# A change to a kernel

A Trainium2 kernel in raw Bass. Each change is traced through the code before it is run; then its result is given, and at the end why.

## The inputs

From the reference program:

~~~python
kernel_name = 'mk_decoder_preln_d1_seqx_r4_f9f6ab'
~~~

The reference program's inputs, by name, type and shape:

~~~text
x: float32 [8, 256, 256]
ctx_1024: float32 [8, 256, 256]
L0_attn_Wq: float32 [256, 256]
L0_attn_bq: float32 [256]
L0_attn_Wk: float32 [256, 256]
L0_attn_bk: float32 [256]
L0_attn_Wv: float32 [256, 256]
L0_attn_bv: float32 [256]
L0_attn_Wo: float32 [256, 256]
L0_attn_bo: float32 [256]
L0_xattn_Wq: float32 [256, 256]
L0_xattn_Wk: float32 [256, 256]
L0_xattn_Wv: float32 [256, 256]
L0_xattn_Wfc: float32 [256, 256]
L0_ffn_gamma: float32 [256]
L0_ffn_beta: float32 [256]
L0_ffn_Wg: float32 [8, 256]
L0_ffn_W1: float32 [8, 256, 1024]
L0_ffn_b1: float32 [8, 1024]
L0_ffn_W2: float32 [8, 1024, 256]
L0_ffn_b2: float32 [8, 256]
~~~

## The kernel

This version passes the check below. Parts that the changes do not touch are left out, as marked.

~~~python
import concourse.bass as bass
from concourse import mybir
from contextlib import ExitStack
import math
NTOK = 2048
D = 256
F = 1024
E = 8
NI = 16
G = 256
NT = 23
NA = 2 * NT
# ... lines 13 to 19 stand in the diff
_at = 0
for _name, _n in (("ident", 128), ("lower", 128), ("ones", 128), ("block", 128), ("head", 8),
                  ("iotas", 128), ("tri", 64), ("thr", 64), ("tok1", 16), ("smi", 8),
                  ("iotae", 8), ("iotaj", NX), ("colj", 2 * NX), ("pidx", 1), ("m01", 2), ("spare", NA)):
# ... lines 24 to 26 left out
def decoder_layer(nc, x, ctx_in, ctxT, aw, ab, awo, xw, xwqT, xfc, ff, gb, wg, consts, out):
# ... lines 28 to 36 left out
    P = 128
    with ExitStack() as top:
        phase = ExitStack()
        top.enter_context(phase)
        def sem(name):
            return top.enter_context(nc.semaphore(name))
        def sb(name, shape, dt=fp32, where=top):
            return where.enter_context(nc.sbuf_tensor(name, shape, dt))
        banks = [top.enter_context(nc.psum_tensor(f"bank{i}", [P, 512], fp32)) for i in range(8)]
# ... lines 46 to 52 left out
        idxg = sb("idxg", [P, NA], i32)
# ... lines 54 to 70 left out
        pb = sb("pb", [P, 2, 2], i32)
        ohA = [sb(f"ohA{k}", [P, 4, 128], fp16) for k in range(2)]
        ohB = [sb(f"ohB{k}", [P, 4, 128], fp16) for k in range(2)]
# ... lines 74 to 80 stand in the diff
        etmp = sb("etmp", [P, E])
        pair = sb("pair", [P, 1])
# ... lines 83 to 89 stand in the diff
        ssum = sb("ssum", [P, 2])
        rcp = sb("rcp", [P, 2])
# ... lines 92 to 98 left out
        def const(name):
            a, b = CONSTS[name]
            return cs[:, a:b]
        ident = const("ident")
# ... lines 103 to 170 left out
        def lies_over(first, behind, n=0):
# ... lines 172 to 178 left out
        xg = [sb("xg0", [P, 2, DG])]
# ... lines 180 to 184 left out
        xg.append(sb("xg1", [P, 2, DG]))
# ... lines 186 to 189 left out
        xf = sb("xf", [P, 2, 256])
# ... lines 191 to 193 left out
        hf = sb("hf", [P, 8, 256])
        hh0 = sb("hh0", [P, 8, 256], f32r)
        xh0 = sb("xh0", [P, 2, 256], f32r)
        xl0 = sb("xl0", [P, 2, 256], f32r)
# ... lines 198 to 205 stand in the diff
            v = t[:, a:a + n]
            return v.rearrange("p (a b) -> p a b", a=shape[0]) if len(shape) == 2 else v
        sel = part(small, 0, NX, 2)
        gx = part(small, 32, 2, E)
# ... lines 210 to 218 stand in the diff
        nx = part(more, 64, 2, E)
        pb_ = part(more, 80, E)
        u_ = part(more, 88, E)
        te = part(more, 96, 2, NX)
# ... lines 223 to 229 stand in the diff
        yb1 = sb("yb1", [P, 2, D])
        w1r, w1h, w1l = [w1r0, w1r1], [w1h0, w1h1], [w1l0, w1l1]
        w2r, w2h, w2l = [w2r0, w2r1], [w2h0, w2h1], [w2l0, w2l1]
        xh, xl, hh, hl, yb = [xh0, xh1], [xl0, xl1], [hh0, hh1], [hl0, hl1], [yb0, yb1]
        d_x = [sem(f"d_x{b}") for b in range(NB)]
        d_c = [sem(f"d_c{k}") for k in range(3)]
        d_ct = [sem(f"d_ct{k}") for k in range(3)]
        d_cs, d_cs2, d_aw, d_gb, d_ab, d_xw, d_wo, d_fc, d_xq, d_wg, d_sp = (
            sem(f"d_{n}") for n in ("cs", "cs2", "aw", "gb", "ab", "xw", "wo", "fc", "xq", "wg", "sp"))
        d_b = [sem(f"d_b{k}") for k in range(2)]
        d_n = [sem(f"d_n{k}") for k in range(3)]
        d_w1 = [sem(f"d_w1{k}") for k in range(2)]
        d_w2 = [sem(f"d_w2{k}") for k in range(2)]
        d_bs = [sem(f"d_bs{k}") for k in range(3)]
        d_g = [sem(f"d_g{n}") for n in range(RING)]
        d_s = sem("d_s")
        c_pool, c_one, c_awh, c_awl, c_xkh, c_xkl, c_qh, c_ql, c_bias = (
            sem(n) for n in ("c_pool", "c_one", "c_awh", "c_awl", "c_xkh", "c_xkl", "c_qh", "c_ql", "c_bias"))
        POOL_ZERO, POOL_EPS, POOL_ONE, POOL_VA, POOL_ALL, POOL_ROUTE = 1, 2, 3, 5, 10, 15
        p_xT, p_q, p_kv, p_aT, p_x1, p_x2T, p_c1, p_KV, p_at, p_kvc, p_m, p_s7, p_xnT, p_lg, p_rk, p_iv = (
            sem(f"p_{n}") for n in ("xT", "q", "kv", "aT", "x1", "x2T", "c1", "KV", "at", "kvc", "m", "s7", "xnT", "lg", "rk", "iv"))
        a_xTh, a_tq, a_tk, a_va, a_aT, a_x2Th, a_sqk, a_vsb, a_sq7, a_qmh, a_xnT, a_cTh, a_kvc, a_fcs, a_es, a_base, a_xln = (
            sem(f"a_{n}") for n in ("xTh", "tq", "tk", "va", "aT", "x2Th", "sqk", "vsb", "sq7", "qmh", "xnT", "cTh", "kvc", "fcs", "es", "base", "xln"))
        v_st, v_mv0, v_mv1, v_mv2, v_xTl, v_phq, v_phk, v_kvb, v_rn, v_rr, v_at, v_x1, v_x2l = (
            sem(f"v_{n}") for n in ("st", "mv0", "mv1", "mv2", "xTl", "phq", "phk", "kvb", "rn", "rr", "at", "x1", "x2l"))
        v_x2Tl, v_wkv, v_qml, v_x2, v_xn, v_inv, v_cnt, v_nm = (
            sem(f"v_{n}") for n in ("x2Tl", "wkv", "qml", "x2", "xn", "inv", "cnt", "nm"))
# ... lines 257 to 264 stand in the diff
            return ap.unsqueeze(1).to_broadcast([P, n, ap.shape[1]])
        def fl(a):
            return a[:, :, :].rearrange("p k i -> p (k i)")
        R = {n: i + 1 for i, n in enumerate(("mx0", "mx1", "ix0", "ix1", "M"))}
        W = {n: i + 1 for i, n in enumerate(("pos", "pq", "pb", "ohA", "ohB"))}
        Q = {n: i + 1 for i, n in enumerate(("ng", "t", "u", "SM"))}
        H = {n: i + 1 for i, n in enumerate(("ds", "de", "den", "rd", "gt", "gM", "G"))}
# ... lines 272 to 278 stand in the diff
        def rex(b, name):
            return len(X_) * (b - NB + 2) + X_[name]
# ... lines 281 to 289 left out
        inv_p = banks[7][:, 128:256]
# ... lines 291 to 314 left out
        def sync(e):
# ... lines 316 to 335 left out
            def load_w1(t):
# ... lines 337 to 342 left out
                if t >= 2:
                    e.wait_ge(m_w1l, 2 * (t - 1))
                if t < NE:
                    e.wait_ge(r_e, ry(t, "tei"))
                    regs[t] = e.value_load(tei[0:1, t:t + 1], min_val=0, max_val=E - 1)
                if t == NE + E:
                    e.wait_ge(r_x, RX["tei"])
# ... lines 350 to 355 stand in the diff
            def load_w2(t):
                k = t % 2
                if t == 0:
                    e.wait_ge(v_x1, 6)
                    e.wait_ge(a_xln, 12)
# ... lines 361 to 370 stand in the diff
                e.dma_start(out[b * 256:(b + 1) * 256, :].rearrange("(i p) d -> p i d", p=P),
                            base[b % 2][:, :, 0:D]).then_inc(d_b[b % 2], 16)
            def write_rows(b):
                e.wait_ge(r_h, rh(b, "G"))
                e.dma_start(xn_d[b * 256:(b + 1) * 256, :].rearrange("(i p) d -> p i d", p=P),
                            xn0[b % 3][:, :, :]).then_inc(d_n[b % 3], 16)
# ... lines 377 to 394 left out
            for s in range(NB):
# ... lines 396 to 398 left out
                    load_ctx(s + 1)
                if s >= 3:
# ... lines 401 to 422 stand in the diff
                k = b % 2
                if b == 0:
                    e.wait_ge(c_awl, 1)
                e.wait_ge(v_xTl, b + 1)
                for m in range(2):
                    c = slice(m * 128, (m + 1) * 128)
# ... lines 429 to 448 left out
            def rank(b):
# ... lines 450 to 461 left out
            def invert(b):
                e.wait_ge(r_w, rw(b, "ohB"))
                if b >= 1:
                    e.wait_ge(v_inv, b)
                for n in range(4):
                    last = e.matmul(inv_p, ohB[b % 2][:, n, :], ohA[b % 2][:, n, :], start=n == 0, stop=n == 3)
                last.then_inc(p_iv, 1)
# ... lines 469 to 471 left out
            def gate_logits(b):
# ... lines 473 to 484 left out
            def attended(b):
                e.wait_ge(v_at, 2 * b + 2)
                transposes(e, at_s[b % 2], banks[0]).then_inc(p_aT, 1)
            def projected(b):
# ... lines 489 to 505 left out
                                        fcs[k][:, j, :], start=j == 0, stop=j == 1)
# ... lines 507 to 512 stand in the diff
                transposes(e, x2l[b % 2], banks[0]).then_inc(p_x2T, 1)
            def crossed(s):
# ... lines 515 to 519 left out
                for i in range(2):
                    c = slice(i * 128, (i + 1) * 128)
# ... lines 522 to 535 left out
            def second(b):
                k = b % 2
                if b == 0:
                    e.wait_ge(c_ql, 2)
                e.wait_ge(v_qml, b + 1)
                e.wait_ge(v_x2Tl, b + 1)
                for i in range(2):
                    c = slice(i * 128, (i + 1) * 128)
                    three(e, banks[bank7(b) + i][:, :], lambda t: x2T_h[k][:, t, c], lambda t: x2T_l[k][:, t, c],
                          lambda t: qm_h[k][:, t, :], lambda t: qm_l[k][:, t, :], 2, True).then_inc(p_s7, 1)
# ... lines 546 to 563 left out
            for s in range(NB):
                if s >= 1:
                    attended(s - 1)
# ... lines 567 to 570 left out
                if s >= 2:
                    xpose_n(s - 2)
# ... lines 573 to 575 left out
                if s >= 2:
# ... lines 577 to 583 stand in the diff
                    second(s - 1)
                attention(s)
                if s >= 2:
                    rank(s - 2)
            def inverse():
                e.wait_ge(r_x, RX["inv"])
                count(NB - 1)
                e.transpose(invT_p, inv[:, :], ident).then_inc(r_invT, 1)
            def select():
                e.wait_ge(r_x, RX["sel"])
                e.matmul(sel_p.rearrange("p (j i) -> p j i", i=2), invT, sel, start=True, stop=True).then_inc(r_sel, 1)
            def xpose(t):
                e.wait_ge(d_g[t % RING], 32 * (t // RING + 1))
                if t == 0:
                    e.wait_ge(v_wkv, 2 * NB)
                    e.wait_ge(a_vsb, 2 * NB)
# ... lines 600 to 605 stand in the diff
                k = t % 2
                if q == 0:
                    e.wait_ge(m_w1l, 2 * t + 2)
                    e.wait_ge(m_xl, t + 1)
# ... lines 610 to 612 left out
                if t == 0 and q == 3:
                    e.wait_ge(m_hf, 2)
                if t == 1 and q == 1:
                    e.wait_ge(m_hf, 8)
# ... lines 617 to 619 left out
                if t >= 2:
                    e.wait_ge(m_hf, 8 * (t - 1) + 2 * q + 2)
                for m in range(2):
                    c = slice((2 * q + m) * 128, (2 * q + m + 1) * 128)
                    last = three(e, banks[bank1(t, q)][:, m * 256:(m + 1) * 256],
                                 lambda j: w1h[k][:, :].rearrange("p (j n) -> p j n", j=2)[:, j, c],
                                 lambda j: w1l[k][:, :].rearrange("p (j n) -> p j n", j=2)[:, j, c],
                                 lambda j: xh[k][:, j, :], lambda j: xl[k][:, j, :], 2, True)
                last.then_inc(m_l1, 1)
# ... lines 629 to 638 stand in the diff
                c = slice(i * 128, (i + 1) * 128)
# ... lines 640 to 684 stand in the diff
            e.dma_start(cs[:, 0:128], consts[:, 0:128]).then_inc(d_cs, 16)
# ... lines 686 to 689 left out
            e.dma_start(out[NTOK:NROW, :].rearrange("(p r) (c d) -> p (r c) d", p=P, d=64),
                        zero[:, :].unsqueeze(1).to_broadcast([P, 8, 64])).then_inc(d_sp, 16)
            def w1_high(t, c):
# ... lines 693 to 703 left out
            def w2_high(t, c):
                k = t % 2
                e.wait_ge(d_w2[k], 16 * (t // 2 + 1))
                if t == 1:
                    e.wait_ge(p_at, 2 * NB)
                if t >= 2:
                    e.wait_ge(m_l2, 2 * (t - 1))
                s = slice(c * 1024, c * 1024 + 1024)
                e.activation(w2h[k][:, s], w2r[k][:, s], ACT.Copy).then_inc(m_w2h, 1)
            def exponents(b):
                k = b % 2
                e.wait_ge(r_g, rg(b, "ng"))
                if b >= 1:
                    e.wait_ge(r_h, rh(b - 1, "gt"))
                for i in range(2):
                    e.activation(es[:, i, :], mx[k][:, i, :], ACT.Exp, bias=ng[k][:, i:i + 1],
                                 accum_out=ssum[:, i:i + 1]).then_inc(a_es, 1)
# ... lines 721 to 725 left out
            def residual(b):
                n = b % 2
                e.wait_ge(g_rb, b + 1)
                if b >= 2:
                    e.wait_ge(d_b[n], 16 * (b // 2))
                for i in range(2):
                    e.activation(base[n][:, i, 0:D], x2[n][:, i, :], ACT.Identity, bias=rb[n][:, 4 + i:5 + i],
                                 scale=rb[n][:, i:i + 1]).then_inc(a_base, 1)
# ... lines 734 to 742 left out
            def attended(b):
# ... lines 744 to 794 left out
            def xn_affine(b):
                if b == 0:
                    e.wait_ge(d_gb, 16)
                    e.wait_ge(d_sp, 16)
                e.wait_ge(p_xnT, b + 1)
                if b >= 2:
                    e.wait_ge(p_lg, b - 1)
                for j in range(2):
                    e.activation(xnT[b % 2][:, j, :], banks[4][:, j * 256:(j + 1) * 256], ACT.Identity,
                                 bias=beta(j), scale=gamma(j)).then_inc(a_xnT, 1)
# ... lines 805 to 866 left out
            def x_affine(t):
                e.wait_ge(m_xp, t + 1)
                if t >= 1:
                    e.wait_ge(m_xl, t)
                for j in range(2):
                    e.activation(xf[:, j, :], bank_x(t)[:, j * 256:(j + 1) * 256], ACT.Identity,
                                 bias=beta(j), scale=gamma(j)).then_inc(m_xf, 1)
            def gelu(t, q):
                k = t % 2
                e.wait_ge(m_l1, 4 * t + q + 1)
# ... lines 877 to 880 left out
                if q % 2 == 0 and t >= 1:
                    e.wait_ge(m_hl, 2 * (t - 1) + q // 2 + 1)
                for m in range(2):
                    j = 2 * q + m
                    e.activation(hf[:, j, :], banks[bank1(t, q)][:, m * 256:(m + 1) * 256], ACT.Gelu_apprx_tanh,
                                 bias=bs_[t % 3][:, j:j + 1]).then_inc(m_hf, 1)
                if q % 2:
                    e.wait_ge(m_hf, 8 * t + 2 * q + 2)
                    if t >= 2 and q == 1:
                        e.wait_ge(m_l2, 2 * (t - 1))
# ... lines 891 to 923 stand in the diff
                    if q >= 2:
                        w2_high(t, q - 2)
# ... lines 926 to 932 stand in the diff
            e.tensor_copy(one_r[:, :], one_f).then_inc(c_one, 1)
# ... lines 934 to 953 left out
            def route_a(b):
# ... lines 955 to 970 left out
                e.tensor_tensor(M[b % 3][:, :, :, :], const("iotae").unsqueeze(1).unsqueeze(1).to_broadcast([P, 2, 2, E]),
                                ix[k][:, :, 0:2].rearrange("p i k -> p k i").unsqueeze(3).to_broadcast([P, 2, 2, E]),
                                ALU.is_equal).then_inc(r_v, 1)
            def own_rank(b):
                k = b % 2
                e.wait_ge(p_rk, b + 1)
                e.tensor_tensor(pe_[k][:, :, :, :], M[b % 3][:, :, :, :], rk_p.unsqueeze(1).to_broadcast([P, 2, 2, E]),
                                ALU.mult).then_inc(r_p, 1)
            def route_b(b):
# ... lines 980 to 991 left out
                e.tensor_tensor(ohA[k][:, :, :], rep(iob[:, :], 4), bc(fl(pq), 128), ALU.is_equal).then_inc(r_w, 1)
                e.wait_ge(r_w, rw(b, "pb"))
                for n in range(4):
                    last = e.tensor_scalar(ohB[k][:, n, :], iob[:, :], fl(pb)[:, n:n + 1], tki[:, 2 * b + n % 2:2 * b + n % 2 + 1],
                                           ALU.is_equal, ALU.mult)
                last.then_inc(r_w, 1)
            def add_inverse(b):
                e.wait_ge(p_iv, b + 1)
                if b == 0:
                    e.tensor_copy(inv[:, :], inv_p).then_inc(v_inv, 1)
                else:
# ... lines 1003 to 1012 stand in the diff
                e.max_index(eix[:, :], emx[:, :], eu[:, :]).then_inc(r_e, 1)
                e.wait_ge(r_e, ry(t, "ix"))
                e.tensor_tensor(te1[:, t, :], const("iotae"), eix[:, 0:1].to_broadcast([P, E]), ALU.is_equal).then_inc(r_e, 1)
                e.tensor_copy(tei[:, t:t + 1], eix[:, 0:1]).then_inc(r_e, 1)
                e.wait_ge(r_e, ry(t, "oh"))
                e.tensor_tensor(etmp[:, :], te1[:, t, :], pr[:, :], ALU.mult).then_inc(r_e, 1)
                e.wait_ge(r_e, ry(t, "tmp"))
                e.tensor_reduce(pair[:, :], etmp[:, :], X, ALU.add).then_inc(r_e, 1)
                e.wait_ge(r_e, ry(t, "pair"))
                e.scalar_tensor_tensor(w, rep(const("iotas")[:, 0:64], 2), pair[:, 0:1],
                                       inv[:, :].rearrange("p (c i) -> p i c", i=2), ALU.is_equal, ALU.mult).then_inc(r_e, 1)
                e.wait_ge(r_e, ry(t, "selt"))
                e.tensor_reduce(ered[:, :], w, X, ALU.add).then_inc(r_e, 1)
                e.wait_ge(r_e, ry(t, "red"))
                e.tensor_scalar(idxg[:, 2 * t:2 * t + 2], ered[:, :], 1.0, None, ALU.subtract).then_inc(r_e, 1)
                e.tensor_tensor(pr[:, :], pr[:, :], te1[:, t, :], ALU.add).then_inc(r_e, 1)
            def keep_count(t):
                e.wait_ge(r_cnt, t + 1)
                e.tensor_copy(cntS[:, t, :], cnt_p).then_inc(v_cnt, 1)
            def w1_low(t, c):
                k = t % 2
                e.wait_ge(m_w1h, 2 * t + c + 1)
                if t == 0:
                    e.wait_ge(a_xln, 4)
                    e.wait_ge(c_ql, 2)
                s = slice(c * 1024, c * 1024 + 1024)
                e.tensor_tensor(w1l[k][:, s], w1r[k][:, s], w1h[k][:, s].bitcast(fp32), ALU.subtract).then_inc(m_w1l, 1)
# ... lines 1040 to 1060 left out
            def second(b):
# ... lines 1062 to 1082 left out
            def first(b):
                k = b % 2
                e.wait_ge(p_x1, b + 1)
                if b >= 2:
                    e.wait_ge(g_xc, b - 1)
                e.tensor_tensor(x1[k][:, :, :], xin[:, 2 * b:2 * b + 2, :],
                                banks[2][:, :].rearrange("p (i n) -> p i n", i=2), ALU.add).then_inc(v_x1, 1)
                e.wait_ge(v_x1, b + 1)
                stats(lambda i: x1[k][:, i, :], 1, k, v_mv1)
            def normed(b):
                e.wait_ge(g_rs, RS["xn", b])
                if b >= 3:
                    e.wait_ge(p_xnT, b - 2)
                    e.wait_ge(d_n[b % 3], 16 * (b // 3))
                for i in range(2):
                    e.tensor_scalar(xn0[b % 3][:, i, 0:D], x2[b % 2][:, i, :], mv[2][b % 2][:, i, 0:1],
                                    rs[4][b % 2][:, 6 + i:7 + i], ALU.subtract, ALU.mult).then_inc(v_xn, 1)
# ... lines 1100 to 1153 left out
            for s in range(NB):
# ... lines 1155 to 1172 left out
                if s >= 3:
                    route_b(s - 3)
# ... lines 1175 to 1177 left out
                if s == NB - 1:
                    w1_low(0, 0)
                    w1_low(0, 1)
                block_kv(s)
                if s >= 3:
# ... lines 1183 to 1204 stand in the diff
            def first_targets():
                c = slice(2 * NE, 2 * NE + 2 * E)
                e.scalar_tensor_tensor(vs[:, c], iv, 0.0, const("spare")[:, c], ALU.is_equal, ALU.mult).then_inc(r_x, 1)
                e.wait_ge(r_x, RX["vs0"])
                e.scalar_tensor_tensor(idxs[:, c], iv, 1.0, vs[:, c], ALU.subtract, ALU.add).then_inc(r_x, 1)
                e.tensor_tensor(inv[:, :], inv[:, :], inv_p, ALU.add).then_inc(r_x, 1)
            def more_tiles():
                e.wait_ge(r_invT, 1)
                e.wait_ge(r_cnt, NE + 1)
                e.tensor_copy(invT, invT_p).then_inc(r_x, 1)
                e.scalar_tensor_tensor(u_, pr[:, :], -256.0, cnt_p, ALU.mult, ALU.add).then_inc(r_x, 1)
                e.wait_ge(r_x, RX["u"])
                e.tensor_tensor(c64, bc(u_, E), const("thr").rearrange("p (e c) -> p e c", c=E), ALU.is_gt).then_inc(r_x, 1)
                e.wait_ge(r_x, RX["c64"])
                e.tensor_reduce(nx[:, 0, :], c64, X, ALU.add).then_inc(r_x, 1)
                e.wait_ge(r_x, RX["nx0"])
                e.tensor_tensor(c64, rep(nx[:, 0, :], E), const("tri").rearrange("p (a c) -> p a c", c=E),
                                ALU.mult).then_inc(r_x, 1)
                e.wait_ge(r_x, RX["c64b"])
                e.tensor_reduce(nx[:, 1, :], c64, X, ALU.add).then_inc(r_x, 1)
                e.wait_ge(r_x, RX["nx1"])
                e.tensor_tensor(pb_, pr[:, :], nx[:, 1, :], ALU.subtract).then_inc(r_x, 1)
                e.tensor_tensor(tg, rep(nx[:, 1, :], NX), bc(const("iotaj"), E), ALU.is_le).then_inc(r_x, 1)
                e.wait_ge(r_x, RX["tg"])
                e.tensor_reduce(te[:, 0, :], tg, X, ALU.add).then_inc(r_x, 1)
                e.wait_ge(r_x, RX["te0"])
                e.tensor_scalar(tei[:, NE:NE + NX], te[:, 0, :], 1.0, None, ALU.subtract).then_inc(r_x, 1)
                e.wait_ge(r_x, RX["tei"])
                e.tensor_tensor(te1[:, NE:NE + NX, :], rep(const("iotae"), NX), bc(tei[:, NE:NE + NX], E), ALU.is_equal).then_inc(r_x, 1)
# ... lines 1234 to 1249 left out
            def w2_low(t, c):
                k = t % 2
                e.wait_ge(m_w2h, 2 * t + c + 1)
                s = slice(c * 1024, c * 1024 + 1024)
                e.tensor_tensor(w2l[k][:, s], w2r[k][:, s], w2h[k][:, s].bitcast(fp32), ALU.subtract).then_inc(m_w2l, 1)
            def x_split(t):
                k = t % 2
                e.wait_ge(m_xf, 2 * t + 2)
                if t >= 2:
                    e.wait_ge(m_l1, 4 * (t - 1))
                e.tensor_copy(xh[k][:, :, :], xf[:, :, :]).then_inc(m_xh, 1)
                e.wait_ge(m_xh, t + 1)
                e.tensor_tensor(xl[k][:, :, :], xf[:, :, :], xh[k][:, :, :].bitcast(fp32), ALU.subtract).then_inc(m_xl, 1)
            def h_low(t, c):
                k = t % 2
                e.wait_ge(m_hh, 2 * t + c + 1)
                s = slice(4 * c, 4 * c + 4)
                e.tensor_tensor(hl[k][:, s, :], hf[:, s, :], hh[k][:, s, :].bitcast(fp32), ALU.subtract).then_inc(m_hl, 1)
            def weigh(t, i):
# ... lines 1269 to 1271 left out
                if NE <= t < NE + E:
                    g = row[:, i, D + t - NE:D + t - NE + 1]
                else:
                    g = gs[:, i:i + 1]
                    if i == 0:
                        a = t if t < NE else t - E
                        e.wait_ge(d_g[t % RING], 32 * (t // RING + 1))
                        e.tensor_tensor(gx, row[:, :, D:DG], rep(te1[:, a, :], 2), ALU.mult).then_inc(m_gx, 1)
                        e.wait_ge(m_gx, 2 * a + 1)
                        e.tensor_reduce(gs, gx, X, ALU.add).then_inc(m_gx, 1)
                        e.wait_ge(m_gx, 2 * a + 2)
                e.wait_ge(m_l2, n + 1)
                e.tensor_tensor(ya[:, i, :], banks[5 + i][:, 0:D], bs_[t % 3][:, 8:8 + D], ALU.add).then_inc(m_ya, 1)
                e.wait_ge(m_ya, n + 1)
# ... lines 1286 to 1330 stand in the diff
                if t < NT:
                    h_low(t, 0)
                if t + 1 < NT:
                    x_split(t + 1)
                if t < NT:
# ... lines 1336 to 1344 stand in the diff
        RS = {}
        _n = 0
        for _s in range(-1, NB):
            for _b, _which, _ops in ((_s - 2, "xn", 2), (_s - 2, "y3", 2), (_s - 1, "ln1", 2), (_s + 1, "ln", 4),
                                     (_s, "k", 2), (_s - 1, "q", 2)):
# ... lines 1350 to 1356 stand in the diff
            e.memset(zero[:, :], 0.0).then_inc(c_pool, 1)
            e.memset(eps[:, 0:1], -0.5).then_inc(c_pool, 1)
# ... lines 1359 to 1366 left out
            e.tensor_scalar(nbq[:, :], gbT[:, :, 2], -1.0, None, ALU.mult).then_inc(c_pool, 1)
            e.wait_ge(c_pool, POOL_EPS)
            def power(r, a, b, c, at):
                e.wait_ge(g_rs, at)
                e.tensor_tensor(r[:, b:c], r[:, a:b], eps[:, 0:1].to_broadcast([P, c - b]), ALU.pow).then_inc(g_rs, 1)
# ... lines 1372 to 1383 left out
            def ranks(b):
                k = b % 2
                e.wait_ge(r_v, rv(b, "M"))
                e.tensor_scalar(ng[k][:, :], mx[k][:, :, 0], -1.0, None, ALU.mult).then_inc(r_g, 1)
                e.tensor_tensor(smt[:, :, :], M[b % 3][:, 0, :, :], M[b % 3][:, 1, :, :], ALU.add).then_inc(r_g, 1)
                e.wait_ge(r_g, rg(b, "t"))
                e.tensor_tensor(smu[:, :], smt[:, 0, :], smt[:, 1, :], ALU.add).then_inc(r_g, 1)
                e.wait_ge(r_g, rg(b, "u"))
                if b >= 1:
                    e.wait_ge(p_rk, b)
                e.tensor_tensor(SM[(b + 1) % 2][:, :], SM[k][:, :], smu[:, :], ALU.add).then_inc(r_g, 1)
            def residual_scale(b):
                r4 = rs[4][b % 2]
                e.tensor_scalar(r4[:, 0:2], mv[2][b % 2][:, :, 1], 1e-5, None, ALU.add).then_inc(g_rs, 1)
                e.wait_ge(g_rs, RS["y3", b] - 1)
                e.tensor_tensor(r4[:, 4:6], r4[:, 0:2], eps[:, 0:1].to_broadcast([P, 2]), ALU.pow).then_inc(g_rs, 1)
            def residual_factors(b):
                n = b % 2
                e.wait_ge(g_rs, RS["y3", b])
                e.tensor_scalar(rb[n][:, 0:2], rs[4][n][:, 4:6], 1.0, None, ALU.add)
                e.tensor_tensor(rb[n][:, 2:4], mv[2][n][:, :, 0], rs[4][n][:, 4:6], ALU.mult).then_inc(g_rm, 1)
                e.wait_ge(g_rm, b + 1)
                e.tensor_scalar(rb[n][:, 4:6], rb[n][:, 2:4], -1.0, None, ALU.mult).then_inc(g_rb, 1)
            def gates(b):
# ... lines 1408 to 1430 left out
            def exponents(b):
# ... lines 1432 to 1442 left out
            def norm_scale(b):
                r4 = rs[4][b % 2]
                e.wait_ge(v_mv2, 2 * b + 2)
                if b >= 2:
                    e.wait_ge(v_xn, 2 * (b - 2) + 2)
                    e.wait_ge(a_base, 2 * (b - 2) + 2)
                e.tensor_scalar(r4[:, 2:4], mv[2][b % 2][:, :, 1], 1.0 + 1e-5, 1e-10, ALU.mult, ALU.add).then_inc(g_rs, 1)
                e.wait_ge(g_rs, RS["xn", b] - 1)
                e.tensor_tensor(r4[:, 6:8], r4[:, 2:4], eps[:, 0:1].to_broadcast([P, 2]), ALU.pow).then_inc(g_rs, 1)
# ... lines 1452 to 1476 left out
            def gather(t):
                k = t % RING
                if t == 0:
                    e.wait_ge(r_e, ry(0, "idxg"))
                    e.wait_ge(d_n[0], 32)
                    e.wait_ge(d_n[1], 16)
# ... lines 1483 to 1490 stand in the diff
                    for b in range(3):
                        e.wait_ge(d_n[b], 16 * ((NB + 2 - b) // 3))
                if t == 5:
# ... lines 1494 to 1509 stand in the diff
            e.tensor_copy(lowb[:, 128:256], const("ones")).then_inc(c_pool, 1)
            e.tensor_copy(iob[:, :], const("iotas")).then_inc(c_pool, 1)
            e.tensor_copy(tki[:, :], const("tok1")).then_inc(c_pool, 1)
            e.tensor_copy(SM[0][:, :], const("smi")).then_inc(c_pool, 1)
            for s in range(NB):
                if s >= 3:
                    gates(s - 3)
                if s >= 2:
                    norm_scale(s - 2)
                    residual_scale(s - 2)
                e.wait_ge(a_cTh, s + 1)
                e.tensor_tensor(cT_l[s % 2][:, :, :], cT[s % 3][:, :, :], cT_h[s % 2][:, :, :].bitcast(fp32),
                                ALU.subtract).then_inc(g_cTl, 1)
# ... lines 1523 to 1530 left out
                if s == 0:
                    for q in range(2):
                        e.wait_ge(c_qh, q + 1)
                        e.tensor_tensor(qm_l[q][:, :, 0:D], xw_f[:, :, 0:D], qm_h[q][:, :, 0:D].bitcast(fp32),
                                        ALU.subtract).then_inc(c_ql, 1)
                if s == NB - 1:
                    gather(0)
                scale_k(s)
                if s >= 2:
# ... lines 1540 to 1559 stand in the diff
            def scatter(t, i):
                n = 2 * t + i
                e.wait_ge(m_yb, n + 1)
# ... lines 1563 to 1566 left out
                if t == NE and i == 0:
                    e.wait_ge(d_b[0], 64)
                    e.wait_ge(d_b[1], 64)
                    e.wait_ge(r_x, RX["idxs0"])
                if t == NE + E and i == 0:
                    e.wait_ge(r_x, RX["idxs1"])
                if t >= 1 and i == 0:
                    e.wait_ge(d_s, 32 * t)
                at = (idxg if t < NE else idxs)[:, n:n + 1]
# ... lines 1576 to 1586 stand in the diff
                scatter(t, 1)
                if t >= 2 and t + RING - 2 < NT:
                    gather(t + RING - 2)
            e.wait_ge(d_s, 16 * 2 * NT)
# ... lines 1591 to 1620 left out
def kernel(**inputs):
# ... lines 1622 to 1651 left out
    args = [nc.dram_tensor(k, v.shape, mb.dt.from_np(v.dtype), kind="ExternalInput").ap() for k, v in arrays.items()]
    args.append(nc.dram_tensor("y_", (NROW, D), mb.dt.float32, kind="ExternalOutput").ap())
# ... lines 1654 to 1656 left out
~~~

## The check

Each version is built for the chip and then run in the instruction-level simulator with its race detector on. The run must end, and the outputs must be finite and agree with the reference within bounds. A version can fail by a data race, a semaphore race, a deadlock, NaN or inf, wrong values, a read of memory that it has not written, or a refusal by the build. The simulator fills memory that was never written with NaN and refuses most reads of bytes that still belong to an earlier tile.

## Change 1, to the kernel above

~~~diff
--- before.py
+++ after.py
@@ -13,7 +13,7 @@
 NROW = NTOK + 256
 NB = 8
 RING = 8
-NE = 2
+NE = 3
 NX = NT - E - NE
 DG = D + E
 CONSTS = {}
@@ -74,7 +74,7 @@
         inv = sb("inv", [P, 128])
         te1 = sb("te1", [P, NE + NX, E])
         tei = sb("tei", [P, NE + NX], i32)
-        cntS = sb("cntS", [P, NE, E])
+        cntS = sb("cntS", [P, 2, E])
         eu = sb("eu", [P, E])
         emx = sb("emx", [P, 8])
         eix = sb("eix", [P, 8], u32)
@@ -83,7 +83,7 @@
         ered = sb("ered", [P, 2])
         pr = sb("pr", [P, E])
         ne = sb("ne", [P, E])
-        nm = sb("nm", [P, E, 3])
+        nm = sb("nm", [P, E, NE + 1])
         sx = sb("sx", [P, 2, 4])
         ng = [sb(f"ng{k}", [P, 2]) for k in range(2)]
         es = sb("es", [P, 2, 8])
@@ -198,8 +198,8 @@
         ya = sb("ya", [P, 2, D])
         hl0 = sb("hl0", [P, 8, 256], f32r)
         hh1 = sb("hh1", [P, 8, 256], f32r)
-        xg.append(sb("xg2", [P, 2, DG]))
-        xg.append(sb("xg3", [P, 2, DG]))
+        xg3 = sb("xg3", [P, 2, DG])
+        xg4 = sb("xg4", [P, 2, DG])
         small = sb("small", [P, 480])
         def part(t, a, *shape):
             n = shape[0] * shape[1] if len(shape) == 2 else shape[0]
@@ -210,9 +210,9 @@
         gs = part(small, 48, 2)
         iv = part(small, 64, 2 * E)
         vs = part(small, 80, NA)
-        t6 = part(small, 128, E, 6)
-        t6m = part(small, 176, E, 6)
-        invT = part(small, 224, 128)
+        t8 = part(small, 128, E, 2 * NE + 2)
+        t8m = part(small, 192, E, 2 * NE + 2)
+        invT = part(small, 256, 128)
         hl1 = sb("hl1", [P, 8, 256], f32r)
         more = sb("more", [P, 384])
         c64 = part(more, 0, E, E)
@@ -223,7 +223,7 @@
         cj = part(more, 128, NX, 2)
         tg = part(more, 160, NX, E)
         tb = part(more, 264, NX, E)
-        xg.append(sb("xg4", [P, 2, DG]))
+        xg += [sb("xg2", [P, 2, DG]), xg3, xg4]
         yb0 = sb("yb0", [P, 2, D])
         for n in range(5, 8):
             xg.append(sb(f"xg{n}", [P, 2, DG]))
@@ -257,8 +257,8 @@
         g_va, g_rs, g_cTl, g_xc, g_rb, g_rm = (sem(f"g_{n}") for n in ("va", "rs", "cTl", "xc", "rb", "rm"))
         r_v, r_p, r_w, r_g, r_h, r_x, r_e, r_ex, r_cnt, r_invT, r_sel = (
             sem(f"r_{n}") for n in ("v", "p", "w", "g", "h", "x", "e", "ex", "cnt", "invT", "sel"))
-        m_w1h, m_w1l, m_w2h, m_w2l, m_xp, m_xf, m_xh, m_xl, m_l1, m_hf, m_hh, m_hl, m_l2, m_ya, m_yb, m_gx, g_w2l = (
-            sem(f"m_{n}") for n in ("w1h", "w1l", "w2h", "w2l", "xp", "xf", "xh", "xl", "l1", "hf", "hh", "hl", "l2", "ya", "yb", "gx", "pool_w2l"))
+        m_w1h, m_w1l, m_w2h, m_w2l, m_xp, m_xf, m_xh, m_xl, m_l1, m_hf, m_hh, m_hl, m_l2, m_ya, m_yb, m_gx = (
+            sem(f"m_{n}") for n in ("w1h", "w1l", "w2h", "w2l", "xp", "xf", "xh", "xl", "l1", "hf", "hh", "hl", "l2", "ya", "yb", "gx"))
         def bc(ap, n):
             return ap.unsqueeze(2).to_broadcast([P, ap.shape[1], n])
         def rep(ap, n):
@@ -272,7 +272,7 @@
         Y = {n: i + 1 for i, n in enumerate(("u", "mx", "ix", "oh", "tei", "tmp", "pair", "selt", "red", "idxg", "pr"))}
         X_ = {n: i + 1 for i, n in enumerate(("d", "e", "s4", "s2", "s1"))}
         RX = {n: i + 1 for i, n in enumerate(
-            ("t6", "t6m", "iv", "idxg0", "vs0", "idxs0", "inv", "invT", "u", "c64", "nx0", "c64b", "nx1", "pb", "tg", "te0", "tei",
+            ("t8", "t8m", "iv", "idxg0", "vs0", "idxs0", "inv", "invT", "u", "c64", "nx0", "c64b", "nx1", "pb", "tg", "te0", "tei",
              "te1h", "tb", "te1", "cj", "sel", "idxg1", "vs1", "idxs1"))}
         def ry(t, name):
             return 1 + len(Y) * t + Y[name]
@@ -350,6 +350,7 @@
                 if t >= NE + E:
                     regs[t] = e.value_load(tei[0:1, t - E:t - E + 1], min_val=0, max_val=E - 1)
                 e.dma_start(w1r[k][:, :], expert(t, 0, 2048)).then_inc(d_w1[k], 16)
+            def load_b(t):
                 if t >= 3:
                     e.wait_ge(m_ya, 2 * (t - 2))
                 e.dma_start(bs_[t % 3][:, :], expert(t, 4096, 4104 + D)).then_inc(d_bs[t % 3], 16)
@@ -361,10 +362,8 @@
                 if t == 1:
                     e.wait_ge(p_c1, 2 * NB)
                     e.wait_ge(g_cTl, NB)
-                if t == 2:
-                    e.wait_ge(g_w2l, 2)
-                if t >= 3:
-                    e.wait_ge(m_w2l, 2 * (t - 2))
+                if t >= 2:
+                    e.wait_ge(m_w2l, 2 * (t - 1))
                 e.dma_start(w2r[k][:, :], expert(t, 2048, 4096)).then_inc(d_w2[k], 16)
             def write_residual(b):
                 e.wait_ge(a_base, 2 * b + 2)
@@ -401,22 +400,30 @@
                     write_rows(s - 3)
                 if s == NB - 1:
                     load_w1(0)
+                    load_b(0)
                     load_w2(0)
                 if s >= 2:
                     write_residual(s - 2)
             load_w1(1)
+            load_b(1)
             load_w2(1)
-            load_w1(2)
             write_residual(NB - 2)
             write_rows(NB - 3)
+            load_w1(2)
+            load_b(2)
+            write_rows(NB - 2)
+            load_w1(3)
             load_w2(2)
-            write_rows(NB - 2)
+            load_w1(4)
             write_rows(NB - 1)
-            e.wait_ge(d_g[3], 32)
-            for t in range(3, NT):
+            load_b(3)
+            load_w2(3)
+            load_b(4)
+            write_residual(NB - 1)
+            load_w2(4)
+            for t in range(5, NT):
                 load_w1(t)
-                if t == 3:
-                    write_residual(NB - 1)
+                load_b(t)
                 load_w2(t)
         def tensor(e):
             def qkv_q(b):
@@ -507,6 +514,8 @@
                 last.then_inc(p_m, 1)
             def xpose_n(b):
                 e.wait_ge(v_xn, 2 * b + 2)
+                if b == NB - 1:
+                    e.wait_ge(m_xf, 6)
                 transposes(e, xn0[b % 3], banks[4]).then_inc(p_xnT, 1)
             def xpose_2(b):
                 e.wait_ge(v_x2l, 2 * b + 2)
@@ -577,7 +586,7 @@
                     gate_logits(s - 2)
                 if s >= 3:
                     invert(s - 3)
-                if s >= NB - NE:
+                if s >= NB - 2:
                     count(s - 3)
                 keys_values(s)
                 if s >= 1:
@@ -600,6 +609,8 @@
                 if t >= 1:
                     e.wait_ge(m_xf, 2 * t)
                 if t == 2:
+                    e.wait_ge(a_xnT, 2 * (NB - 1))
+                if t == 3:
                     e.wait_ge(a_xnT, 2 * NB)
                 transposes(e, xg[t % RING], bank_x(t)).then_inc(m_xp, 1)
             def layer1(t, q):
@@ -629,10 +640,7 @@
             def layer2(t, i):
                 k = t % 2
                 if i == 0:
-                    if t == 0:
-                        e.wait_ge(g_w2l, 2)
-                    else:
-                        e.wait_ge(m_w2l, 2 * t)
+                    e.wait_ge(m_w2l, 2 * t + 2)
                     e.wait_ge(m_hl, 2 * t + 2)
                 if t >= 1:
                     e.wait_ge(m_ya, 2 * (t - 1) + i + 1)
@@ -640,45 +648,52 @@
                 three(e, banks[5 + i][:, 0:D], lambda j: hh[k][:, j, c], lambda j: hl[k][:, j, c],
                       lambda j: w2h[k][:, :].rearrange("p (j n) -> p j n", j=8)[:, j, :],
                       lambda j: w2l[k][:, :].rearrange("p (j n) -> p j n", j=8)[:, j, :], 8, True).then_inc(m_l2, 1)
+            attended(NB - 1)
             xpose(0)
-            attended(NB - 1)
             projected(NB - 1)
+            invert(NB - 3)
+            xpose_n(NB - 2)
+            gate_logits(NB - 2)
             layer1(0, 0)
             xpose_2(NB - 1)
-            xpose_n(NB - 2)
             layer1(0, 1)
+            rank(NB - 2)
+            layer1(0, 2)
             second(NB - 1)
             xpose(1)
-            invert(NB - 3)
-            layer1(0, 2)
-            gate_logits(NB - 2)
             layer1(0, 3)
+            invert(NB - 2)
             layer1(1, 0)
-            rank(NB - 2)
+            xpose(2)
             layer1(1, 1)
+            layer1(1, 2)
             xpose_n(NB - 1)
-            layer1(1, 2)
             layer1(1, 3)
-            invert(NB - 2)
             gate_logits(NB - 1)
             layer2(0, 0)
+            rank(NB - 1)
             layer2(0, 1)
-            rank(NB - 1)
+            layer1(2, 0)
+            layer1(2, 1)
+            invert(NB - 1)
+            layer1(2, 2)
+            layer1(2, 3)
             layer2(1, 0)
-            invert(NB - 1)
             layer2(1, 1)
-            xpose(2)
-            for t in range(2, NT + 1):
+            xpose(3)
+            layer2(2, 0)
+            layer2(2, 1)
+            for t in range(3, NT + 1):
                 for q in range(4):
                     if t < NT:
                         layer1(t, q)
                     if q == 1 and t + 1 < NT:
                         xpose(t + 1)
-                if t == 3:
+                if t == 4:
                     inverse()
-                if t == 4:
+                if t == 5:
                     select()
-                if t >= 3:
+                if t >= 4:
                     layer2(t - 1, 0)
                     layer2(t - 1, 1)
         def scalar(e):
@@ -891,33 +906,40 @@
                     s = slice(2 * q - 2, 2 * q + 2)
                     e.activation(hh[k][:, s, :], hf[:, s, :], ACT.Copy).then_inc(m_hh, 1)
             e.activation(gelu_at[:, :], eps[:, 2:3], ACT.Gelu_apprx_tanh)
+            w2_high(0, 0)
+            attended(NB - 1)
             x_affine(0)
-            attended(NB - 1)
+            w2_high(0, 1)
+            residual(NB - 2)
+            xn_affine(NB - 2)
             out_high(NB - 1)
-            w2_high(0, 0)
-            w2_high(0, 1)
             gelu(0, 0)
             x2T_high(NB - 1)
-            xn_affine(NB - 2)
-            gelu(0, 1)
             w1_high(1, 0)
             w1_high(1, 1)
-            residual(NB - 2)
+            gelu(0, 1)
+            gelu(0, 2)
             squares_q(NB - 1)
             x_affine(1)
-            gelu(0, 2)
             gelu(0, 3)
-            gelu(1, 0)
-            gelu(1, 1)
-            xn_affine(NB - 1)
             w2_high(1, 0)
-            gelu(1, 2)
-            w2_high(1, 1)
-            gelu(1, 3)
             w1_high(2, 0)
             w1_high(2, 1)
             x_affine(2)
-            for t in range(2, NT):
+            gelu(1, 0)
+            w2_high(1, 1)
+            xn_affine(NB - 1)
+            gelu(1, 1)
+            w1_high(3, 0)
+            gelu(1, 2)
+            gelu(1, 3)
+            w1_high(3, 1)
+            w2_high(2, 0)
+            w2_high(2, 1)
+            for q in range(4):
+                gelu(2, q)
+            x_affine(3)
+            for t in range(3, NT):
                 for q in range(4):
                     if q < 2 and t + 1 < NT:
                         w1_high(t + 1, q)
@@ -926,7 +948,7 @@
                     gelu(t, q)
                     if q == 1 and t + 1 < NT:
                         x_affine(t + 1)
-                        if t == 2:
+                        if t == 3:
                             residual(NB - 1)
         def vector(e):
             e.wait_ge(c_pool, POOL_ONE)
@@ -1003,10 +1025,10 @@
                     e.wait_ge(v_inv, b)
                     e.tensor_tensor(inv[:, :], inv[:, :], inv_p, ALU.add).then_inc(v_inv, 1)
             def early_tile(t):
-                w = ohA[(t + 1) % 2][:, :, :].bitcast(fp32)[:, 0:2, :]
+                w = ohA[0 if t else 1][:, :, :].bitcast(fp32)[:, 0:2, :]
                 e.wait_ge(r_e, ry(t - 1, "pr") if t else 1)
-                e.wait_ge(v_cnt, t + 1)
-                e.scalar_tensor_tensor(eu[:, :], pr[:, :], -256.0, cntS[:, t, :], ALU.mult, ALU.add).then_inc(r_e, 1)
+                e.wait_ge(v_cnt, min(t, 1) + 1)
+                e.scalar_tensor_tensor(eu[:, :], pr[:, :], -256.0, cntS[:, min(t, 1), :], ALU.mult, ALU.add).then_inc(r_e, 1)
                 e.wait_ge(r_e, ry(t, "u"))
                 e.max(emx[:, :], eu[:, :]).then_inc(r_e, 1)
                 e.wait_ge(r_e, ry(t, "mx"))
@@ -1183,22 +1205,23 @@
                     add_inverse(s - 3)
                 if s == 1:
                     e.tensor_scalar(pr[:, :], const("iotae"), 8.0, None, ALU.mult).then_inc(r_e, 1)
-                if s >= NB - NE:
-                    keep_count(s - NB + NE)
+                if s >= NB - 2:
+                    keep_count(s - NB + 2)
                 if s >= 2:
                     route_a(s - 2)
                 attention(s)
             def first_rows():
                 e.wait_ge(p_iv, NB)
                 e.wait_ge(v_inv, NB - 1)
-                e.tensor_tensor(t6, inv[:, :].rearrange("p (e c) -> p e c", e=E)[:, :, 0:6],
-                                inv_p.rearrange("p (e c) -> p e c", e=E)[:, :, 0:6], ALU.add).then_inc(r_x, 1)
-                e.wait_ge(r_x, RX["t6"])
+                n = 2 * NE + 2
+                e.tensor_tensor(t8, inv[:, :].rearrange("p (e c) -> p e c", e=E)[:, :, 0:n],
+                                inv_p.rearrange("p (e c) -> p e c", e=E)[:, :, 0:n], ALU.add).then_inc(r_x, 1)
+                e.wait_ge(r_x, RX["t8"])
                 e.wait_ge(v_nm, 2)
-                e.tensor_tensor(t6m.rearrange("p e (n i) -> p e n i", i=2), t6.rearrange("p e (n i) -> p e n i", i=2),
-                                nm[:, :, :].unsqueeze(3).to_broadcast([P, E, 3, 2]), ALU.mult).then_inc(r_x, 1)
-                e.wait_ge(r_x, RX["t6m"])
-                e.tensor_reduce(iv.rearrange("p (e i) -> p e i", i=2), t6m.rearrange("p e (n i) -> p e i n", i=2),
+                e.tensor_tensor(t8m.rearrange("p e (n i) -> p e n i", i=2), t8.rearrange("p e (n i) -> p e n i", i=2),
+                                nm[:, :, :].unsqueeze(3).to_broadcast([P, E, NE + 1, 2]), ALU.mult).then_inc(r_x, 1)
+                e.wait_ge(r_x, RX["t8m"])
+                e.tensor_reduce(iv.rearrange("p (e i) -> p e i", i=2), t8m.rearrange("p e (n i) -> p e i n", i=2),
                                 X, ALU.add).then_inc(r_x, 1)
                 e.wait_ge(r_x, RX["iv"])
                 e.tensor_scalar(idxg[:, 2 * NE:2 * NE + 2 * E], iv, 1.0, 0.0, ALU.subtract, ALU.max).then_inc(r_x, 1)
@@ -1286,45 +1309,59 @@
                 if t >= 2 and i == 0:
                     e.wait_ge(d_s, 32 * (t - 1))
                 e.tensor_scalar(yb[k][:, i, :], ya[:, i, :], g, None, ALU.mult).then_inc(m_yb, 1)
+            def left_over():
+                e.scalar_tensor_tensor(ne[:, :], const("iotae"), -8.0, pr[:, :], ALU.mult, ALU.add).then_inc(v_nm, 1)
+                e.wait_ge(v_nm, 1)
+                e.tensor_tensor(nm[:, :, :], bc(ne[:, :], NE + 1), rep(const("iotae")[:, 0:NE + 1], E), ALU.is_equal).then_inc(v_nm, 1)
+            second(NB - 2)
             own_rank(NB - 3)
+            route_b(NB - 3)
+            normed(NB - 2)
             early_tile(1)
+            first(NB - 1)
+            add_inverse(NB - 3)
             x_split(0)
-            first(NB - 1)
-            second(NB - 2)
             x1_normed(NB - 1)
-            normed(NB - 2)
+            route_a(NB - 2)
+            early_tile(2)
             x2T_low(NB - 1)
-            route_b(NB - 3)
+            own_rank(NB - 2)
             w1_low(1, 0)
+            route_b(NB - 2)
             w1_low(1, 1)
-            h_low(0, 0)
-            e.scalar_tensor_tensor(ne[:, :], const("iotae"), -8.0, pr[:, :], ALU.mult, ALU.add).then_inc(v_nm, 1)
-            e.wait_ge(v_nm, 1)
-            e.tensor_tensor(nm[:, :, :], bc(ne[:, :], 3), rep(const("iotae")[:, 0:3], E), ALU.is_equal).then_inc(v_nm, 1)
             x_split(1)
             second(NB - 1)
-            add_inverse(NB - 3)
-            route_a(NB - 2)
+            add_inverse(NB - 2)
+            h_low(0, 0)
             normed(NB - 1)
             h_low(0, 1)
-            own_rank(NB - 2)
-            route_b(NB - 2)
+            w2_low(0, 0)
+            w2_low(0, 1)
+            w1_low(2, 0)
+            route_a(NB - 1)
+            w1_low(2, 1)
+            x_split(2)
+            own_rank(NB - 1)
             h_low(1, 0)
-            add_inverse(NB - 2)
-            route_a(NB - 1)
+            route_b(NB - 1)
+            h_low(1, 1)
+            left_over()
+            w2_low(1, 0)
+            first_rows()
+            w2_low(1, 1)
             weigh(0, 0)
+            w1_low(3, 0)
+            w1_low(3, 1)
             weigh(0, 1)
-            h_low(1, 1)
-            own_rank(NB - 1)
-            route_b(NB - 1)
-            w2_low(1, 0)
-            w2_low(1, 1)
-            first_rows()
-            w1_low(2, 0)
-            w1_low(2, 1)
             first_targets()
-            x_split(2)
-            for t in range(2, NT + 1):
+            h_low(2, 0)
+            h_low(2, 1)
+            w2_low(2, 0)
+            w2_low(2, 1)
+            weigh(1, 0)
+            x_split(3)
+            weigh(1, 1)
+            for t in range(3, NT + 1):
                 if t < NT - 1:
                     w1_low(t + 1, 0)
                     w1_low(t + 1, 1)
@@ -1336,9 +1373,9 @@
                     w2_low(t, 0)
                     w2_low(t, 1)
                     h_low(t, 1)
-                if t == 3:
+                if t == 4:
                     more_tiles()
-                if t == 4:
+                if t == 5:
                     more_rows()
                 weigh(t - 1, 0)
                 weigh(t - 1, 1)
@@ -1350,7 +1387,7 @@
                 if 0 <= _b < NB:
                     _n += _ops
                     RS[_which, _b] = _n
-        for _which, _b in (("ln1", NB - 1), ("xn", NB - 2), ("y3", NB - 2), ("q", NB - 1), ("xn", NB - 1), ("y3", NB - 1)):
+        for _which, _b in (("xn", NB - 2), ("y3", NB - 2), ("ln1", NB - 1), ("q", NB - 1), ("xn", NB - 1), ("y3", NB - 1)):
             _n += 2
             RS[_which, _b] = _n
         def gpsimd(e):
@@ -1483,8 +1520,8 @@
                     e.wait_ge(d_n[2], 16)
                     e.wait_ge(v_x1, NB - 1)
                     e.wait_ge(a_xln, 2 * (NB - 1))
-                if t == 1:
-                    e.wait_ge(r_e, ry(1, "idxg"))
+                if 1 <= t < NE:
+                    e.wait_ge(r_e, ry(t, "idxg"))
                     e.wait_ge(d_n[1], 32)
                 if t == NE:
                     e.wait_ge(r_x, RX["idxg0"])
@@ -1494,16 +1531,11 @@
                     e.wait_ge(p_lg, NB)
                 if t == NE + E:
                     e.wait_ge(r_x, RX["idxg1"])
-                rows = (4 + t) * 256 if t < NE else NTOK
+                rows = (4 + min(t, 1)) * 256 if t < NE else NTOK
                 for i in range(2):
                     e.indirect_dma_start(
                         out=xg[k][:, i, :], out_offset=None, in_=xn_d[0:rows, :],
                         in_offset=bass.IndirectOffsetOnAxis(ap=idxg[:, 2 * t + i:2 * t + i + 1], axis=0)).then_inc(d_g[k], 16)
-            def w2_low(t, c):
-                k = t % 2
-                e.wait_ge(m_w2h, 2 * t + c + 1)
-                s = slice(c * 1024, c * 1024 + 1024)
-                e.tensor_tensor(w2l[k][:, s], w2r[k][:, s], w2h[k][:, s].bitcast(fp32), ALU.subtract).then_inc(g_w2l, 1)
             ln_scale(0)
             e.wait_ge(d_cs2, 16)
             e.tensor_copy(lowb[:, 0:128], const("lower")).then_inc(c_pool, 1)
@@ -1540,20 +1572,19 @@
                     ranks(s - 2)
                 if s >= 1:
                     scale_q(s - 1)
+            gates(NB - 3)
+            norm_scale(NB - 2)
+            residual_scale(NB - 2)
+            residual_factors(NB - 2)
             gather(1)
             scale_1(NB - 1)
-            norm_scale(NB - 2)
-            residual_scale(NB - 2)
             with_context(NB - 1)
-            residual_factors(NB - 2)
-            gates(NB - 3)
-            w2_low(0, 0)
+            exponents(NB - 2)
+            gather(2)
+            ranks(NB - 2)
             scale_q(NB - 1)
+            gates(NB - 2)
             norm_scale(NB - 1)
-            ranks(NB - 2)
-            w2_low(0, 1)
-            exponents(NB - 2)
-            gates(NB - 2)
             exponents(NB - 1)
             gates(NB - 1)
             ranks(NB - 1)
@@ -1576,11 +1607,11 @@
                 e.indirect_dma_start(
                     out=out[:, :], out_offset=bass.IndirectOffsetOnAxis(ap=at, axis=0),
                     in_=yb[t % 2][:, i, :], in_offset=None, compute_op=ALU.add).then_inc(d_s, 16)
-            gather(2)
             gather(3)
+            gather(4)
             residual_scale(NB - 1)
             residual_factors(NB - 1)
-            for t in range(4, RING):
+            for t in range(5, RING):
                 gather(t)
             for t in range(NT):
                 scatter(t, 0)
~~~

### Trace

1. The hunks in order.
   - `NE` 2 to 3, so `NX` = 23-8-3 = 12.
   - `cntS` fixed at 2 rows; `nm` becomes [P, E, 4].
   - xg2, xg3 and xg4 swap places in SBUF; `small` holds `t8`, `t8m` and a moved `invT`.
   - `g_w2l` is dropped; the `RX` names change.
   - sync: `load_b` is split off, the `m_w2l` threshold changes and the tail is reordered.
   - tensor: `xpose_n(7)` waits `m_xf` 6; `count` is gated by `s >= NB - 2`; `xpose` and `layer2` waits change; the tail is reordered, with `inverse` at t=4 and `select` at t=5.
   - scalar: tail reordered for tiles 0 to 2.
   - vector: `early_tile` picks its scratch and count row; `keep_count` gate; `first_rows` widened; `left_over` added; tail reordered; `more_tiles` at t=4, `more_rows` at t=5.
   - gpsimd: `RS` order, `gather` waits and rows, its `w2_low` removed, tail reordered.

2. Tile budget. The tiles are 3 early, 8 first and 12 extra, 23 in total. Top-2 of 2048 tokens gives 4096 assignments. The worst sum of per-expert ceilings is floor((4096-8)/256)+8 = 23, so the total still fits.

3. Is early tile 2 always full? `cntS[:, min(t, 1), :]` holds the count through block 4: 5*256*2 = 2560 assignments. After two early tiles 2048 remain, so the largest of 8 is at least 256. Its slots are filled by blocks 0 to 4. `rows` = 5*256 = 1280 covers them even though `inv` also holds block 5 by then. Row writes: `d_n[0]` 32 (blocks 0, 3), `d_n[2]` 16 (block 2), `d_n[1]` 32 (blocks 1, 4). The waits cover all five blocks.

4. Parts of `small`: `sel` 0 to 24, `gx` 32 to 48, `gs` 48 to 50, `iv` 64 to 80, `vs` 80 to 126, `t8` 128 to 192, `t8m` 192 to 256, `invT` 256 to 384 of 480. No overlap. In `more`, `te` ends at 120, `cj` at 152, `tg` at 256 and `tb` at 360 of 384. All fit.

5. Does scratch `w` in `early_tile(2)` meet a live one-hot? It is `ohA[0]`. `route_b(5)` writes `ohA[1]`. The last reader of the one-hot in `ohA[0]` is `invert(4)`, whose `p_iv` 5 was awaited by `add_inverse(4)`. `route_b(6)` rewrites `ohA[0]` later on the same queue, after the reduce that `ry(t, "red")` awaits. Closed.

6. Does `early_tile(2)` read `inv` stale after `add_inverse(5)`? Several VectorE instructions lie between them. The Trainium skill's VectorE page says that one intervening op removes the measured same-engine stale read. The chain also waits on `r_e` values from ops that follow the add on a strict FIFO queue. Closed.

7. Moving `w2_low` to vector: `layer2(0,0)` waits `m_w2l` 2, supplied by `w2_low(0,0)` and `w2_low(0,1)`. `load_w2(2)` waits `m_w2l` 2 and `load_w2(3)` waits 4. `layer2(t)` waits 2t+2. The counts are consistent, and no printed wait on `g_w2l` is left.

8. Bank 4: `xpose(2)` waits `a_xnT` 14, from `xn_affine(6)`. `xpose_n(7)` waits `m_xf` 6, from `x_affine(2)`. `xpose(3)` waits `a_xnT` 16. On scalar, `x_affine(2)` precedes `xn_affine(7)`, so no cycle arises. The body of `bank_x` is left out.

9. Tail order. `gather(2)` needs `ry(2, "idxg")`; vector reaches `early_tile(2)` after `route_a(6)` and `x1_normed(7)`. The latter needs `scale_1(7)`, which precedes `gather(2)` on gpsimd. `early_tile(2)` also precedes `own_rank(6)`, which needs tensor's `rank(6)`. `first_rows` needs `p_iv` 8; tensor's `invert(7)` follows `layer1(2,1)`. That layer needs `w1_low(2,*)` and `x_split(2)`, both earlier on vector. No cycle is visible. What scalar's `out_high` feeds is left out, so its new place behind `xn_affine(6)` cannot be judged. The memory under the moved xg2 is also left out.

10. Which other uses of `NE` were tied to the number of counts? In the old code `count` ran for `s >= NB - NE`, at s=6 and 7, so NE times. `inverse()` then called `count(NB - 1)`, making NE+1 = 3. `keep_count(t)` waits `r_cnt` t+1, at 1 and then 2, which fits one increment per `count`. The body of `count` is left out, but old `more_tiles` waited `e.wait_ge(r_cnt, NE + 1)` = 3, exactly the third count.

11. The same sum after the change. `if s >= NB - 2: count(s - 3)` runs at s=6 and s=7, giving `r_cnt` 1 and 2. The new tensor tail has no bare `count` call. At t=4, `inverse()` calls `count(NB - 1)`, giving 3. No other call is printed, and the diff leaves `count` alone. Final value: 3.

12. `more_tiles` is not touched by any hunk. The hunk around `first_rows` ends before it, and the later ones only alter when it is called. Its line `e.wait_ge(r_cnt, NE + 1)` now means 4. Could the omitted `count` body scale with `NE`? The `keep_count` thresholds 1 and 2 remain, and one count per threshold is what they encode. If `count` raised the semaphore by more, the old `keep_count(1)` and `more_tiles` waits would be met before their own counts. So 4 is never reached.

13. Consequence. On vector, trip t=4 enters `more_tiles()`, passes `r_invT` 1 and stops at `r_cnt` 4. `weigh(3, 0)` and all later `h_low`, `x_split` and `w1_low` never run. Tensor at t=5 reaches `select()`, which waits for `RX["sel"]` from `more_tiles`. Sync at t = NE+E = 11 would wait for `RX["tei"]`. Gpsimd's `scatter(3, 0)` waits `m_yb` 7, which needs `weigh(3, 0)`. All engines stop.

14. Weighing. The unreachable `r_cnt` threshold is certain on every schedule. The hidden places, `out_high` and the bytes under xg2, are only possible faults; a cycle at `out_high` would be a hang as well. The arithmetic of tiles, rows, scratch and `m_w2l` closes. The forecast is a hang in vector's `more_tiles`, waiting for a fourth count when only three are issued.

Verdict before the run: it deadlocks (chance of passing: 4 in 100).

### Result

The version deadlocked.

~~~text
DeadlockException: Deadlock detected!
simulate(): machine quiescent with 21 timeline(s) still parked — deadlock:
  core 0 I-1374: parked on SemWait { wait: SyncWait { sync_type: semaphore, id: 131, ant_name: Some("d_w11"), wait_mode: sem_ge_imm, wait_value: Some(64), wait_reg: None }, receive_overhead_ns: 4 }
  core 0 I-229: parked on SemWait { wait: SyncWait { sync_type: semaphore, id: 239, ant_name: Some("m_ya"), wait_mode: sem_ge_imm, wait_value: Some(8), wait_reg: None }, receive_overhead_ns: 0 }
  core 0 I-3042: parked on SemWait { wait: SyncWait { sync_type: semaphore, id: 223, ant_name: Some("r_cnt"), wait_mode: sem_ge_imm, wait_value: Some(4), wait_reg: None }, receive_overhead_ns: 7 }
  core 0 I-4262: parked on SemWait { wait: SyncWait { sync_type: semaphore, id: 240, ant_name: Some("m_yb"), wait_mode: sem_ge_imm, wait_value: Some(7), wait_reg: None }, receive_overhead_ns: 8 }
[cut]
~~~

## Trying a fix

Steps 10 to 12 found this fault. The parked line `r_cnt` with `wait_value: Some(4)` is `more_tiles`, where `NE + 1` became 4 while the counts stay three. The repair is to wait for 3, since a fourth count would serve no reader. The message is cut.

~~~diff
--- before.py
+++ after.py
@@ -1234,5 +1234,5 @@
             def more_tiles():
                 e.wait_ge(r_invT, 1)
-                e.wait_ge(r_cnt, NE + 1)
+                e.wait_ge(r_cnt, 3)
                 e.tensor_copy(invT, invT_p).then_inc(r_x, 1)
                 e.scalar_tensor_tensor(u_, pr[:, :], -256.0, cnt_p, ALU.mult, ALU.add).then_inc(r_x, 1)
~~~

The third count comes from `inverse()` just before its transpose, so a wait for 3 is reachable and still covers the total in `cnt_p`. No semaphore increment or space total changes. The risk is a second fault that the hang hid: the bytes under the moved `xg2`, the left-out constants built from `NE`, or a race in the reordered tails. The printed counts close, which favours a pass. Chance of passing: 72 in 100.

The patched version passed the check.

The run confirms the cause: with the wait at 3 the program ends and agrees with the reference. That the bytes under `xg2` and the left-out constants hold up is shown for the simulator; the patched version was not run on a chip. The patch cures the fault and adds no order. It gives up nothing of the change. The printed code shows no other wait on `r_cnt` that needs mending.

## Why change 1 failed

The rule comes from the code: a wait must not exceed the increments that can reach it. Before the change, the guard `if s >= NB - NE:` and the threshold `NE + 1` both followed `NE`, and with `NE` 2 they agreed. The Trainium skill's page on debugging hangs names unsatisfiable semaphore waits as a cause of hangs, so a chip would hang too (not run).

The trace in hindsight. Steps 10 to 12 decided it, and they hold. Step 13 goes astray for the sync queue: "Sync at t = NE+E = 11 would wait" for `RX["tei"]`. It never gets there: `load_b(6)` needs `m_ya` 2*(6-2) = 8, and only 6 are given before the stall. Its stop for `scatter(3, 0)` is right. Step 12 inferred one increment per `count` from a left-out body, and the pass with 3 supports it. The doubts of steps 8 and 9 on `bank_x`, `out_high` and the bytes under xg2 also stand in the patched version, so the simulator accepts them.

To carry over. When a constant changes and some loop guards are rewritten from it to a literal, search every wait on the semaphore those loops raise, functions outside the diff included, and recount increments against each threshold.
